# A change to a kernel

A Trainium2 kernel in raw Bass. Each change is traced through the code before it is run; then its result is given, and at the end why.

## The inputs

The reference program's inputs, by name, type and shape:

~~~text
r_bottom_output: float32 [512, 128]
ids: int32 [512, 26]
tbl_0: float32 [125000, 128]
tbl_1: float32 [1000, 128]
tbl_2: float32 [1000, 128]
tbl_3: float32 [12500, 128]
tbl_4: float32 [1000, 128]
tbl_5: float32 [1000, 128]
tbl_6: float32 [12500, 128]
tbl_7: float32 [1250, 128]
tbl_8: float32 [12500, 128]
tbl_9: float32 [12500, 128]
tbl_10: float32 [12500, 128]
tbl_11: float32 [1000, 128]
tbl_12: float32 [1250, 128]
tbl_13: float32 [1000, 128]
tbl_14: float32 [1000, 128]
tbl_15: float32 [12500, 128]
tbl_16: float32 [1000, 128]
tbl_17: float32 [12500, 128]
tbl_18: float32 [1250, 128]
tbl_19: float32 [12500, 128]
tbl_20: float32 [12500, 128]
tbl_21: float32 [1250, 128]
tbl_22: float32 [1000, 128]
tbl_23: float32 [1000, 128]
tbl_24: float32 [1000, 128]
tbl_25: float32 [1000, 128]
W_top1: float32 [479, 512]
b_top1: float32 [512]
W_top2: float32 [512, 256]
b_top2: float32 [256]
W_top3: float32 [256, 1]
~~~

## The kernel

This version passes the check below.

~~~python
import concourse.bass as bass
from concourse import mybir
from contextlib import ExitStack
BATCH, DIM, TABLES = 512, 128, 26
FEATURES = TABLES + 1
SLOTS = 32
TILE = 128
TILES = BATCH // TILE
HID1, HID2 = 512, 256
TURN = 4
STRIPS = 4
STRIP_ITEMS = TILE // STRIPS
BANDS = (FEATURES - 1) // 2
FIRSTS_PER_CHUNK = 9
CHUNKS = FEATURES // FIRSTS_PER_CHUNK
CHUNK_ROWS = FIRSTS_PER_CHUNK * BANDS
BIAS_ROW = CHUNK_ROWS
SMALL = [1, 2, 4, 5, 11, 13, 14, 16, 22, 23, 24, 25]
BIG = [7, 12]
BIG_COUPLES = [2]
PICKED = SMALL[:4] + BIG + SMALL[4:]
PICKS = len(PICKED)
COUPLES = PICKS // 2
GATHERED = [f for f in range(TABLES) if f not in PICKED]
ORDER = PICKED + GATHERED
SMALL_ROWS, BIG_ROWS = 1000, 1250
RPP, BIG_RPP = -(-SMALL_ROWS // 128), -(-BIG_ROWS // 128)
RAWS = 3
WARM_UP = 14
HALF = RPP // 2
FIRST_G = 1 + PICKS
TURNS = [list(range(i, min(i + TURN, FEATURES))) for i in range(FIRST_G, FEATURES, TURN)]
NT = len(TURNS)
def rpp(i):
    return BIG_RPP if i // 2 in BIG_COUPLES else RPP
def places(i):
    half = rpp(i) // 2
    return list(range(half, rpp(i))) + list(range(1, half)) + [0]
def dve_onehots(j):
    return sum((2 if k == 0 else 1) * (rpp(2 * k) - 1) for k in range(j))
def act_onehots(j):
    return sum(2 if k == 0 else 1 for k in range(j))
AFTER_PICK = {2: [(0, 0)], 3: [(0, 1)], 4: [(0, 2)], 6: [(1, 0)], 7: [(1, 1)], 8: [(1, 2)], 10: [(2, 0)], 11: [(2, 1)],
              13: [(2, 2)]}
TAIL_TURNS = [(3, 0), ("z", 0), (3, 1), ("z", 1), (3, 2), ("z", 2), ("z", 3)]
TURN_ORDER = [rows for i in range(PICKS) for rows in AFTER_PICK.get(i, [])] + TAIL_TURNS
PLACE = {what: n for n, what in enumerate(TURN_ORDER)}
BY_ACT = [n < len(TURN_ORDER) - len(TAIL_TURNS) for n in range(len(TURN_ORDER))]
COPIES = [BY_ACT[:n + 1].count(BY_ACT[n]) for n in range(len(TURN_ORDER))]
def dlrm_tower(nc, bottom_turned, ids, picked_ids, picked, tables, w1, w2, b2, w3, out):
    f32, f32r, i32 = mybir.dt.float32, mybir.dt.float32r, mybir.dt.int32
    ALU, ACT = mybir.AluOpType, mybir.ActivationFunctionType
    with ExitStack() as ctx:
        def sb(name, shape, dt=f32):
            return ctx.enter_context(nc.sbuf_tensor(name, shape, dt))
        def ps(name, shape):
            return ctx.enter_context(nc.psum_tensor(name, shape, f32))
        def sem(name):
            return ctx.enter_context(nc.semaphore(name))
        ids_all = sb("ids_all", [128, TILES, TABLES], i32)
        ids_wide = [sb(f"ids_wide{i}", [128, 2, BATCH], i32) for i in range(2)]
        row_int = sb("row_int", [128, RPP + BIG_RPP], i32)
        row_of = sb("row_of", [128, RPP + BIG_RPP])
        minus_row = sb("minus_row", [128, RPP + BIG_RPP])
        distance = sb("distance", [128, 2, BATCH])
        table_raw = [sb(f"table_raw{i}", [128, BIG_RPP, DIM]) for i in range(RAWS)]
        table_hi = [sb(f"table_hi{i}", [128, BIG_RPP, DIM], f32r) for i in range(2)]
        table_lo = [sb(f"table_lo{i}", [128, BIG_RPP, DIM], f32r) for i in range(2)]
        onehot = [sb(f"onehot{i}", [128, RPP, 2, BATCH], f32r) for i in range(2)]
        bottom_t = sb("bottom_t", [128, BATCH])
        rows = [sb(f"rows{i}", [128, FEATURES - FIRST_G, DIM]) for i in range(2)]
        features = sb("features", [128, BATCH // 2, FEATURES, 2])
        grams = sb("grams", [128, FEATURES - 1 + BANDS, SLOTS])
        bands = [sb(f"bands{i}", [128, CHUNKS, CHUNK_ROWS]) for i in range(2)]
        pairs = [sb(f"pairs{i}", [128, CHUNKS, TILE]) for i in range(2)]
        ident = sb("ident", [128, 128])
        with nc.sbuf_tensor("onehot_far", [128, BIG_RPP - RPP, 2, BATCH], f32r) as onehot_far:
            pass
        w1_sb = sb("w1_sb", [128, CHUNKS + 1, HID1])
        w2_sb = sb("w2_sb", [128, HID1 // 128, HID2])
        b2_sb = sb("b2_sb", [128, HID2 // 128])
        w3_sb = sb("w3_sb", [128, HID2 // 128])
        h1 = sb("h1", [128, HID1 // 128, TILE])
        h2 = sb("h2", [128, HID2 // 128, TILE])
        y_sb = distance[0:1, 0, :]
        turn_ps = [ps(f"turn_ps{i}", [128, TURN, TILE]) for i in range(2)]
        prod_ps = [ps(f"prod_ps{i}", [128, STRIP_ITEMS, SLOTS]) for i in range(2)]
        mlp_ps = [ps(f"mlp_ps{i}", [128, 4, TILE]) for i in range(2)]
        pick_ps = mlp_ps
        def first_row(i):
            return RPP if rpp(i) > RPP else 0
        def onehot_of(i, c):
            if c < RPP:
                return onehot[i // 2 % 2][:, c, :, :]
            return onehot_far[:, c - RPP, :, :]
        ids_in = sem("ids_in")
        first_wide_in = sem("first_wide_in")
        wide_in = [sem(f"wide_in{i}") for i in range(2)]
        first_half_in = sem("first_half_in")
        first_hi_ready = sem("first_hi_ready")
        first_lo_ready = sem("first_lo_ready")
        table_in = [sem(f"table_in{i}") for i in range(RAWS)]
        bottom_in = sem("bottom_in")
        w1_in = sem("w1_in")
        mlp_in = sem("mlp_in")
        rows_in = [[sem(f"rows_in{i}_{g}") for g in range(NT)] for i in range(2)]
        ident_zero = sem("ident_zero")
        ident_ready = sem("ident_ready")
        row_int_ready = sem("row_int_ready")
        row_of_ready = sem("row_of_ready")
        minus_row_ready = sem("minus_row_ready")
        distance_ready = sem("distance_ready")
        onehot_act = sem("onehot_act")
        hi_ready = sem("hi_ready")
        lo_ready = sem("lo_ready")
        onehot_ready = sem("onehot_ready")
        picked_done = sem("picked_done")
        picks_ready = sem("picks_ready")
        fills_ready = sem("fills_ready")
        warm_ready = sem("warm_ready")
        bottom_ready = sem("bottom_ready")
        turned = sem("turned")
        turn_dve = sem("turn_dve")
        turn_act = sem("turn_act")
        prods_done = sem("prods_done")
        grams_ready = sem("grams_ready")
        bands_ready = sem("bands_ready")
        h1_done = sem("h1_done")
        h1_ready = sem("h1_ready")
        h2_done = sem("h2_done")
        h2_ready = sem("h2_ready")
        y_done = sem("y_done")
        y_ready = sem("y_ready")
        out_done = sem("out_done")
        block = ctx.enter_context(nc.Block())
        @block.sync
        def _(sp):
            sp.dma_start(ids_all[:], ids).then_inc(ids_in, 16)
            sp.dma_start(table_raw[0][:, HALF:RPP, :], picked[0][:, HALF:RPP, :]).then_inc(first_half_in, 16)
            sp.dma_start(table_raw[0][:, 0:HALF, :], picked[0][:, 0:HALF, :]).then_inc(table_in[0], 16)
            sp.dma_start(ids_wide[0][:, 1, :], picked_ids[0][1].partition_broadcast(128)).then_inc(wide_in[0], 16)
            for i in range(1, PICKS):
                if i % 2 == 1 and i + 1 < PICKS:
                    j = (i + 1) // 2
                    if j >= 2:
                        sp.wait_ge(onehot_ready, dve_onehots(j - 1))
                        sp.wait_ge(distance_ready, act_onehots(j - 1))
                    sp.dma_start(ids_wide[j % 2][:], picked_ids[j].partition_broadcast(128)).then_inc(wide_in[j % 2], 16)
                if i >= RAWS:
                    sp.wait_ge(lo_ready, i - RAWS + 1)
                    sp.wait_ge(hi_ready, i - RAWS + 1)
                sp.dma_start(table_raw[i % RAWS][:, 0:rpp(i), :], picked[i]).then_inc(table_in[i % RAWS], 16)
                if i == 2:
                    sp.dma_start(bottom_t[:], bottom_turned).then_inc(bottom_in, 16)
            sp.wait_ge(picked_done, 2 * BIG_COUPLES[-1] + 2)
            for c in range(CHUNKS + 1):
                sp.dma_start(w1_sb[:, c, :], w1[128 * c:128 * c + 128, :]).then_inc(w1_in, 16)
            sp.dma_start(w2_sb[:], w2.rearrange("(c p) n -> p c n", p=128)).then_inc(mlp_in, 16)
            sp.dma_start(b2_sb[:], b2).then_inc(mlp_in, 16)
            sp.dma_start(w3_sb[:], w3).then_inc(mlp_in, 16)
            sp.wait_ge(y_ready, TILES)
            sp.dma_start(out.rearrange("b n -> n b"), y_sb).then_inc(out_done, 16)
            sp.wait_ge(out_done, 16)
        @block.gpsimd
        def _(pool):
            nc.gpsimd.iota(row_int[:, 0:RPP], pattern=[[1, RPP]], base=0, channel_multiplier=RPP
                           ).then_inc(row_int_ready, 1)
            nc.gpsimd.iota(row_int[:, RPP:], pattern=[[1, BIG_RPP]], base=0, channel_multiplier=BIG_RPP
                           ).then_inc(row_int_ready, 1)
            nc.gpsimd.memset(ident[:], 0.0).then_inc(ident_zero, 1)
            pool.wait_ge(ident_zero, 1)
            nc.gpsimd.affine_select(out=ident[:], in_=ident[:], compare_op=ALU.not_equal, fill=1.0, base=0,
                                    pattern=[[-1, 128]], channel_multiplier=1).then_inc(ident_ready, 1)
            pool.wait_ge(ids_in, 16)
            for t in range(TILES):
                for g, turn in enumerate(TURNS):
                    if t >= 2:
                        pool.wait_ge(turned, PLACE[(t - 2, g)] + 1)
                    for slot in turn:
                        table = ORDER[slot - 1]
                        nc.gpsimd.indirect_dma_start(
                            out=rows[t % 2][:, slot - FIRST_G, :], out_offset=None, in_=tables[table],
                            in_offset=bass.IndirectOffsetOnAxis(ap=ids_all[:, t, table:table + 1], axis=0),
                        ).then_inc(rows_in[t % 2][g], 16)
        def copy_turned(engine_copy, n):
            what, part = TURN_ORDER[n]
            if what == "z":
                return engine_copy(pairs[part % 2][0:CHUNK_ROWS, :, :], turn_ps[n % 2][0:CHUNK_ROWS, 0:CHUNKS, :])
            slots = TURNS[part]
            dst = features[:, bass.ts(what, TILE // 2), slots[0]:slots[-1] + 1, :].rearrange("p b f i -> p f b i")
            return engine_copy(dst, turn_ps[n % 2][:, 0:len(slots), :].rearrange("p f (b i) -> p f b i", i=2))
        @block.vector
        def _(dve):
            def low_half(i, begin, end):
                return nc.vector.tensor_tensor(table_lo[i % 2][:, begin:end, :], table_raw[i % RAWS][:, begin:end, :],
                                               table_hi[i % 2][:, begin:end, :].bitcast(f32), ALU.subtract)
            def pick_operands(i):
                j = i // 2
                if i == 0:
                    dve.wait_ge(first_wide_in, 16)
                elif i == 1 or i % 2 == 0:
                    dve.wait_ge(wide_in[j % 2], 16 * (j // 2 + 1))
                if i % 2 == 0 and j >= 2:
                    dve.wait_ge(picked_done, 2 * (j - 1))
                for c in places(i)[:-1]:
                    row = row_of[:, first_row(i) + c:first_row(i) + c + 1]
                    if j == 0:
                        nc.vector.tensor_scalar(onehot[0][:, c, i, :], ids_wide[0][:, i, :], row,
                                                None, ALU.is_equal).then_inc(onehot_ready, 1)
                    elif i % 2 == 0:
                        nc.vector.tensor_scalar(onehot_of(i, c), ids_wide[j % 2][:], row,
                                                None, ALU.is_equal).then_inc(onehot_ready, 1)
                if i == 0:
                    dve.wait_ge(first_half_in, 16)
                    dve.wait_ge(first_hi_ready, 1)
                    low_half(0, HALF, RPP).then_inc(first_lo_ready, 1)
                dve.wait_ge(table_in[i % RAWS], 16 * (i // RAWS + 1))
                dve.wait_ge(hi_ready, i + 1)
                if i >= 2:
                    dve.wait_ge(picked_done, i - 1)
                low_half(i, 0, HALF if i == 0 else rpp(i)).then_inc(lo_ready, 1)
            def turn_out(n):
                dve.wait_ge(turned, n + 1)
                copy_turned(nc.vector.tensor_copy, n).then_inc(turn_dve, 1)
            def grams_out(t):
                dve.wait_ge(prods_done, t + 1)
                by_second = prod_ps[t % 2][:].rearrange("p m c -> p c m")
                if t >= 1:
                    dve.wait_ge(bands_ready, 2 * t)
                nc.vector.transpose(grams[:, 0:FEATURES - 1, :], by_second[:, 1:FEATURES, :]
                                    ).then_inc(grams_ready, 1)
                nc.vector.transpose(grams[:, FEATURES - 1:, :], by_second[:, 0:BANDS, :]
                                    ).then_inc(grams_ready, 1)
            nc.vector.memset(h1[:, 0, :], 0.0).then_inc(warm_ready, 1)
            dve.wait_ge(row_int_ready, 2)
            nc.vector.tensor_copy(row_of[:], row_int[:]).then_inc(row_of_ready, 1)
            for i in range(2):
                nc.vector.memset(pairs[i][96:128, :, :], 1.0).then_inc(fills_ready, 1)
                nc.vector.memset(prod_ps[i][:], 0.0).then_inc(fills_ready, 1)
            dve.wait_ge(row_of_ready, 1)
            for i in range(PICKS):
                pick_operands(i)
            dve.wait_ge(fills_ready, 4)
            grams_out(0)
            turn_out(PLACE[(3, 0)])
            turn_out(PLACE[("z", 0)])
            grams_out(1)
            turn_out(PLACE[(3, 1)])
            turn_out(PLACE[("z", 1)])
            grams_out(2)
            turn_out(PLACE[(3, 2)])
            turn_out(PLACE[("z", 2)])
            grams_out(3)
            turn_out(PLACE[("z", 3)])
        @block.scalar
        def _(act):
            def table_high(i):
                j = i // 2
                minus = minus_row[:, first_row(i):first_row(i) + 1]
                if i == 0:
                    act.wait_ge(first_wide_in, 16)
                elif i == 1 or i % 2 == 0:
                    act.wait_ge(wide_in[j % 2], 16 * (j // 2 + 1))
                if i % 2 == 0 and j >= 1:
                    act.wait_ge(onehot_act, act_onehots(j))
                if j == 0:
                    nc.scalar.activation(distance[:, i, :], ids_wide[0][:, i, :], ACT.Abs, bias=minus
                                         ).then_inc(distance_ready, 1)
                elif i % 2 == 0:
                    nc.scalar.activation(distance[:], ids_wide[j % 2][:], ACT.Abs, bias=minus
                                         ).then_inc(distance_ready, 1)
                if i == 0:
                    act.wait_ge(first_half_in, 16)
                    nc.scalar.copy(table_hi[0][:, HALF:RPP, :], table_raw[0][:, HALF:RPP, :]
                                   ).then_inc(first_hi_ready, 1)
                act.wait_ge(table_in[i % RAWS], 16 * (i // RAWS + 1))
                if i >= 2:
                    act.wait_ge(picked_done, i - 1)
                end = HALF if i == 0 else rpp(i)
                nc.scalar.copy(table_hi[i % 2][:, 0:end, :], table_raw[i % RAWS][:, 0:end, :]).then_inc(hi_ready, 1)
                if j == 0:
                    act.wait_ge(distance_ready, i + 1)
                    nc.scalar.activation(onehot[0][:, 0, i, :], distance[:, i, :], ACT.Relu, bias=1.0, scale=-4.0
                                         ).then_inc(onehot_act, 1)
                elif i % 2 == 0:
                    act.wait_ge(distance_ready, act_onehots(j + 1))
                    if j >= 2:
                        act.wait_ge(picked_done, 2 * (j - 1))
                    nc.scalar.activation(onehot[j % 2][:, 0, :, :], distance[:], ACT.Relu, bias=1.0, scale=-4.0
                                         ).then_inc(onehot_act, 1)
            def pick_out(i):
                act.wait_ge(picked_done, i + 1)
                nc.scalar.copy(features[:, :, 1 + i, :],
                               pick_ps[i % 2][:].rearrange("p a (b i) -> p (a b) i", i=2)
                               ).then_inc(picks_ready, 1)
            def turn_out(n):
                act.wait_ge(turned, n + 1)
                copy_turned(nc.scalar.copy, n).then_inc(turn_act, 1)
            def bands_out(t):
                gram = grams[:]
                for half, (begin, end) in enumerate(((0, 1), (1, CHUNKS))):
                    act.wait_ge(grams_ready, 2 * t + half + 1)
                    band = bass.AP(gram.tensor, gram.offset + (SLOTS + 1) * FIRSTS_PER_CHUNK * begin,
                                   [gram.ap[0], [SLOTS + 1, FIRSTS_PER_CHUNK * (end - begin)], [SLOTS, BANDS]])
                    nc.scalar.copy(bands[t % 2][:, begin:end, :].rearrange("p q (f d) -> p (q f) d", d=BANDS), band
                                   ).then_inc(bands_ready, 1)
            def h1_out(t, bank):
                act.wait_ge(h1_done, 2 * t + bank + 1)
                nc.scalar.activation(h1[:, 2 * bank:2 * bank + 2, :], mlp_ps[bank][:, 0:2, :], ACT.Relu
                                     ).then_inc(h1_ready, 1)
            def h2_out(t, bank):
                act.wait_ge(h2_done, 2 * t + bank + 1)
                nc.scalar.activation(h2[:, bank, :], mlp_ps[bank][:, 2, :], ACT.Relu, bias=b2_sb[:, bank:bank + 1]
                                     ).then_inc(h2_ready, 1)
            def y_out(t):
                act.wait_ge(y_done, t + 1)
                nc.scalar.copy(y_sb[:, bass.ts(t, TILE)], mlp_ps[0][0:1, 3, :]).then_inc(y_ready, 1)
            act.dma_start(ids_wide[0][:, 0, :], picked_ids[0][0].partition_broadcast(128)).then_inc(first_wide_in, 16)
            act.wait_ge(row_int_ready, 2)
            nc.scalar.activation(minus_row[:], row_int[:], ACT.Copy, scale=-1.0).then_inc(minus_row_ready, 1)
            act.wait_ge(minus_row_ready, 1)
            for i in range(PICKS + 2):
                if i < PICKS:
                    table_high(i)
                if i == 3:
                    act.wait_ge(bottom_in, 16)
                    nc.scalar.copy(features[:, :, 0, :], bottom_t[:].rearrange("p (b i) -> p b i", i=2)).then_inc(bottom_ready, 1)
                for rows_of in AFTER_PICK.get(i - 2, []):
                    turn_out(PLACE[rows_of])
                if 1 <= i <= PICKS:
                    pick_out(i - 1)
            act.wait_ge(fills_ready, 4)
            act.wait_ge(mlp_in, 48)
            act.wait_ge(onehot_act, act_onehots(COUPLES))
            bands_out(0)
            bands_out(1)
            h1_out(0, 0)
            h1_out(0, 1)
            h2_out(0, 0)
            h2_out(0, 1)
            y_out(0)
            bands_out(2)
            h1_out(1, 0)
            h1_out(1, 1)
            h2_out(1, 0)
            h2_out(1, 1)
            y_out(1)
            bands_out(3)
            h1_out(2, 0)
            h1_out(2, 1)
            h2_out(2, 0)
            h2_out(2, 1)
            y_out(2)
            h1_out(3, 0)
            h1_out(3, 1)
            h2_out(3, 0)
            h2_out(3, 1)
            y_out(3)
        @block.tensor
        def _(pe):
            def pick(i):
                if i == 0:
                    pe.wait_ge(first_hi_ready, 1)
                else:
                    pe.wait_ge(hi_ready, i + 1)
                if i >= 2:
                    pe.wait_ge(picks_ready, i - 1)
                acc = pick_ps[i % 2][:].rearrange("p a b -> p (a b)")
                for n, c in enumerate(places(i)):
                    if i == 0 and n == HALF:
                        pe.wait_ge(hi_ready, 1)
                    before = dve_onehots(i // 2) + (RPP - 1 if i == 1 else 0)
                    if c == 0:
                        pe.wait_ge(onehot_act, i + 1 if i < 2 else act_onehots(i // 2 + 1))
                    elif i % 2 == 0 or i == 1:
                        pe.wait_ge(onehot_ready, before + n + 1)
                    nc.tensor.matmul(acc, table_hi[i % 2][:, c, :], onehot_of(i, c)[:, i % 2, :],
                                     start=(n == 0), stop=False)
                if i == 0:
                    pe.wait_ge(first_lo_ready, 1)
                else:
                    pe.wait_ge(lo_ready, i + 1)
                for n, c in enumerate(places(i)):
                    if i == 0 and n == HALF:
                        pe.wait_ge(lo_ready, 1)
                    last = nc.tensor.matmul(acc, table_lo[i % 2][:, c, :], onehot_of(i, c)[:, i % 2, :],
                                            start=False, stop=(n == rpp(i) - 1))
                last.then_inc(picked_done, 1)
            def copied(n):
                pe.wait_ge(turn_act if BY_ACT[n] else turn_dve, COPIES[n])
            def turn_bank_free(n):
                if n >= 2:
                    copied(n - 2)
            def turn(t, g):
                n = PLACE[(t, g)]
                pe.wait_ge(rows_in[t % 2][g], 16 * len(TURNS[g]) * (t // 2 + 1))
                turn_bank_free(n)
                for i, slot in enumerate(TURNS[g]):
                    last = nc.tensor.transpose(turn_ps[n % 2][:, i, :], rows[t % 2][:, slot - FIRST_G, :], ident[:])
                last.then_inc(turned, 1)
            def products(t, half):
                if half == 0:
                    for g in range(NT):
                        copied(PLACE[(t, g)])
                    if t >= 2:
                        pe.wait_ge(grams_ready, 2 * (t - 1))
                for m in range(STRIP_ITEMS // 2 * half, STRIP_ITEMS // 2 * (half + 1)):
                    for s in range(STRIPS):
                        b = TILE * t + STRIP_ITEMS * s + m
                        item = features[:, b // 2, :, b % 2]
                        last = nc.tensor.matmul(prod_ps[t % 2][32 * s:32 * s + FEATURES, m, 0:FEATURES],
                                                item, item, start=True, stop=True)
                if half == 1:
                    last.then_inc(prods_done, 1)
            def pairs_turn(t):
                n = PLACE[("z", t)]
                turn_bank_free(n)
                for q in range(CHUNKS):
                    if q < 2:
                        pe.wait_ge(bands_ready, 2 * t + q + 1)
                    last = nc.tensor.transpose(turn_ps[n % 2][0:CHUNK_ROWS, q, :], bands[t % 2][:, q, :], ident[:])
                last.then_inc(turned, 1)
            def layer1_units(t, n, c, start, stop):
                rhs = bottom_t[:, bass.ts(t, TILE)] if c == CHUNKS else pairs[t % 2][:, c, :]
                return nc.tensor.matmul(mlp_ps[n // 2][:, n % 2, :], w1_sb[:, c, 128 * n:128 * n + 128], rhs,
                                        start=start, stop=stop, skip_group_check=True)
            def layer1(t):
                for n in (2, 3, 0, 1):
                    if n == 0 and t >= 1:
                        pe.wait_ge(y_ready, t)
                    layer1_units(t, n, CHUNKS, n % 2 == 0, False)
                copied(PLACE[("z", t)])
                for n in range(4):
                    for c in range(CHUNKS):
                        last = layer1_units(t, n, c, False, c == CHUNKS - 1)
                    if n % 2 == 1:
                        last.then_inc(h1_done, 1)
            def layer2(t):
                for m in range(2):
                    for c in range(4):
                        if m == 0 and c % 2 == 0:
                            pe.wait_ge(h1_ready, 2 * t + c // 2 + 1)
                        last = nc.tensor.matmul(mlp_ps[m][:, 2, :], w2_sb[:, c, 128 * m:128 * m + 128], h1[:, c, :],
                                                start=(c == 0), stop=(c == 3))
                    last.then_inc(h2_done, 1)
            def layer3(t):
                for m in range(2):
                    pe.wait_ge(h2_ready, 2 * t + m + 1)
                    last = nc.tensor.matmul(mlp_ps[0][0:1, 3, :], w3_sb[:, m:m + 1], h2[:, m, :],
                                            start=(m == 0), stop=(m == 1))
                last.then_inc(y_done, 1)
            pe.wait_ge(warm_ready, 1)
            for _ in range(WARM_UP):
                nc.tensor.matmul(turn_ps[0][:, 0, :], h1[:, 0, :], h1[:, 0, :], start=True, stop=True)
            for i in range(PICKS):
                pick(i)
                for rows_of in AFTER_PICK.get(i, []):
                    if rows_of == (0, 0):
                        pe.wait_ge(ident_ready, 1)
                    turn(*rows_of)
            pe.wait_ge(fills_ready, 4)
            pe.wait_ge(bottom_ready, 1)
            pe.wait_ge(picks_ready, PICKS)
            products(0, 0)
            products(0, 1)
            turn(3, 0)
            products(1, 0)
            pairs_turn(0)
            products(1, 1)
            turn(3, 1)
            pe.wait_ge(w1_in, 16 * (CHUNKS + 1))
            pe.wait_ge(mlp_in, 48)
            layer1(0)
            products(2, 0)
            pairs_turn(1)
            layer2(0)
            layer3(0)
            products(2, 1)
            turn(3, 2)
            layer1(1)
            products(3, 0)
            pairs_turn(2)
            layer2(1)
            layer3(1)
            products(3, 1)
            layer1(2)
            pairs_turn(3)
            layer2(2)
            layer3(2)
            layer1(3)
            layer2(3)
            layer3(3)
_GATHERED = [f"tbl_{f}" for f in GATHERED]
def kernel(**inputs):
    import numpy as _np
    import concourse.bacc as _bacc
    from concourse import mybir as _mybir
    from concourse.bass_utils import run_bass_kernel_spmd as _run
    arrays = {n: _np.ascontiguousarray(inputs[n]) for n in ["W_top2"] + _GATHERED}
    arrays["bottom_turned"] = _np.ascontiguousarray(_np.asarray(inputs["r_bottom_output"]).T)
    for n in ("b_top2", "W_top3"):
        arrays[n] = _np.ascontiguousarray(_np.asarray(inputs[n]).reshape(HID2 // 128, 128).T)
    ids = _np.asarray(inputs["ids"])
    arrays["picked_ids"] = _np.ascontiguousarray(ids[:, PICKED].T).reshape(COUPLES, 2, BATCH)
    small = _np.zeros((len(SMALL), 128 * RPP, DIM), _np.float32)
    for i, f in enumerate(SMALL):
        small[i, :SMALL_ROWS] = _np.asarray(inputs[f"tbl_{f}"])
    arrays["picked_small"] = small.reshape(len(SMALL), 128, RPP, DIM)
    big = _np.zeros((len(BIG), 128 * BIG_RPP, DIM), _np.float32)
    for i, f in enumerate(BIG):
        big[i, :BIG_ROWS] = _np.asarray(inputs[f"tbl_{f}"])
    arrays["picked_big"] = big.reshape(len(BIG), 128, BIG_RPP, DIM)
    arrays["ids"] = _np.ascontiguousarray(ids.reshape(TILES, TILE, TABLES).transpose(1, 0, 2))
    w = _np.asarray(inputs["W_top1"])
    w1 = _np.zeros(((CHUNKS + 1) * 128, HID1), w.dtype)
    pair_row = _np.zeros((FEATURES, FEATURES), _np.int64)
    first, second = _np.triu_indices(FEATURES, k=1)
    pair_row[first, second] = pair_row[second, first] = _np.arange(len(first))
    feature = _np.array([0] + [1 + f for f in ORDER])
    one = _np.repeat(_np.arange(FEATURES), BANDS)
    other = (one + 1 + _np.tile(_np.arange(BANDS), FEATURES)) % FEATURES
    for q in range(CHUNKS):
        part = slice(CHUNK_ROWS * q, CHUNK_ROWS * (q + 1))
        w1[128 * q:128 * q + CHUNK_ROWS] = w[pair_row[feature[one[part]], feature[other[part]]]]
    w1[BIAS_ROW] = _np.asarray(inputs["b_top1"])
    w1[128 * CHUNKS:] = w[len(first):]
    arrays["W_top1"] = w1
    nc = _bacc.Bacc("TRN2", target_bir_lowering=False, num_devices=1)
    ap = {n: nc.dram_tensor(f"in_{n}_dram", a.shape, _mybir.dt.from_np(a.dtype), kind="ExternalInput").ap()
          for n, a in arrays.items()}
    out = nc.dram_tensor("out_0_dram", (BATCH, 1), _mybir.dt.float32, kind="ExternalOutput").ap()
    dlrm_tower(nc, ap["bottom_turned"], ap["ids"], ap["picked_ids"],
               [ap["picked_big"][BIG.index(f)] if f in BIG else ap["picked_small"][SMALL.index(f)] for f in PICKED],
               {f: ap[f"tbl_{f}"] for f in GATHERED}, ap["W_top1"], ap["W_top2"],
               ap["b_top2"], ap["W_top3"], out)
    r = _run(nc, [{f"in_{n}_dram": a for n, a in arrays.items()}], core_ids=[0])
    return r.results[0]["out_0_dram"]
~~~

## The check

Each version is built for the chip and then run in the instruction-level simulator with its race detector on. The run must end, and the outputs must be finite and agree with the reference within bounds. A version can fail by a data race, a semaphore race, a deadlock, NaN or inf, wrong values, a read of memory that it has not written, or a refusal by the build. The simulator fills memory that was never written with NaN and refuses most reads of bytes that still belong to an earlier tile.

## Change 1, to the kernel above

~~~diff
--- before.py
+++ after.py
@@ -82,7 +82,7 @@
         w3_sb = sb("w3_sb", [128, HID2 // 128])
         h1 = sb("h1", [128, HID1 // 128, TILE])
         h2 = sb("h2", [128, HID2 // 128, TILE])
-        y_sb = distance[0:1, 0, :]
+        y_sb = sb("y_sb", [128, TILES])
         turn_ps = [ps(f"turn_ps{i}", [128, TURN, TILE]) for i in range(2)]
         prod_ps = [ps(f"prod_ps{i}", [128, STRIP_ITEMS, SLOTS]) for i in range(2)]
         mlp_ps = [ps(f"mlp_ps{i}", [128, 4, TILE]) for i in range(2)]
@@ -158,9 +158,10 @@
             sp.dma_start(w2_sb[:], w2.rearrange("(c p) n -> p c n", p=128)).then_inc(mlp_in, 16)
             sp.dma_start(b2_sb[:], b2).then_inc(mlp_in, 16)
             sp.dma_start(w3_sb[:], w3).then_inc(mlp_in, 16)
-            sp.wait_ge(y_ready, TILES)
-            sp.dma_start(out.rearrange("b n -> n b"), y_sb).then_inc(out_done, 16)
-            sp.wait_ge(out_done, 16)
+            for t in range(TILES):
+                sp.wait_ge(y_ready, t + 1)
+                sp.dma_start(out[bass.ts(t, TILE), :], y_sb[:, t:t + 1]).then_inc(out_done, 16)
+            sp.wait_ge(out_done, 16 * TILES)
         @block.gpsimd
         def _(pool):
             nc.gpsimd.iota(row_int[:, 0:RPP], pattern=[[1, RPP]], base=0, channel_multiplier=RPP
@@ -305,16 +306,16 @@
                     nc.scalar.copy(bands[t % 2][:, begin:end, :].rearrange("p q (f d) -> p (q f) d", d=BANDS), band
                                    ).then_inc(bands_ready, 1)
             def h1_out(t, bank):
-                act.wait_ge(h1_done, 2 * t + bank + 1)
+                act.wait_ge(h1_done, 2 * t + (1 - bank) + 1)
                 nc.scalar.activation(h1[:, 2 * bank:2 * bank + 2, :], mlp_ps[bank][:, 0:2, :], ACT.Relu
                                      ).then_inc(h1_ready, 1)
             def h2_out(t, bank):
-                act.wait_ge(h2_done, 2 * t + bank + 1)
+                act.wait_ge(h2_done, 2 * t + (1 - bank) + 1)
                 nc.scalar.activation(h2[:, bank, :], mlp_ps[bank][:, 2, :], ACT.Relu, bias=b2_sb[:, bank:bank + 1]
                                      ).then_inc(h2_ready, 1)
             def y_out(t):
                 act.wait_ge(y_done, t + 1)
-                nc.scalar.copy(y_sb[:, bass.ts(t, TILE)], mlp_ps[0][0:1, 3, :]).then_inc(y_ready, 1)
+                nc.scalar.copy(y_sb[:, t:t + 1], mlp_ps[0][:, 3, 0:1]).then_inc(y_ready, 1)
             act.dma_start(ids_wide[0][:, 0, :], picked_ids[0][0].partition_broadcast(128)).then_inc(first_wide_in, 16)
             act.wait_ge(row_int_ready, 2)
             nc.scalar.activation(minus_row[:], row_int[:], ACT.Copy, scale=-1.0).then_inc(minus_row_ready, 1)
@@ -334,27 +335,27 @@
             act.wait_ge(onehot_act, act_onehots(COUPLES))
             bands_out(0)
             bands_out(1)
+            h1_out(0, 1)
             h1_out(0, 0)
-            h1_out(0, 1)
+            h2_out(0, 1)
             h2_out(0, 0)
-            h2_out(0, 1)
             y_out(0)
             bands_out(2)
+            h1_out(1, 1)
             h1_out(1, 0)
-            h1_out(1, 1)
+            h2_out(1, 1)
             h2_out(1, 0)
-            h2_out(1, 1)
             y_out(1)
             bands_out(3)
+            h1_out(2, 1)
             h1_out(2, 0)
-            h1_out(2, 1)
+            h2_out(2, 1)
             h2_out(2, 0)
-            h2_out(2, 1)
             y_out(2)
+            h1_out(3, 1)
             h1_out(3, 0)
-            h1_out(3, 1)
+            h2_out(3, 1)
             h2_out(3, 0)
-            h2_out(3, 1)
             y_out(3)
         @block.tensor
         def _(pe):
@@ -425,28 +426,31 @@
                 return nc.tensor.matmul(mlp_ps[n // 2][:, n % 2, :], w1_sb[:, c, 128 * n:128 * n + 128], rhs,
                                         start=start, stop=stop, skip_group_check=True)
             def layer1(t):
-                for n in (2, 3, 0, 1):
-                    if n == 0 and t >= 1:
+                for bank in (1, 0):
+                    if bank == 0 and t >= 1:
                         pe.wait_ge(y_ready, t)
-                    layer1_units(t, n, CHUNKS, n % 2 == 0, False)
-                copied(PLACE[("z", t)])
-                for n in range(4):
-                    for c in range(CHUNKS):
-                        last = layer1_units(t, n, c, False, c == CHUNKS - 1)
-                    if n % 2 == 1:
-                        last.then_inc(h1_done, 1)
+                    for n in (2 * bank, 2 * bank + 1):
+                        layer1_units(t, n, CHUNKS, n % 2 == 0, False)
+                    if bank == 1 and t >= 1:
+                        layer3(t - 1)
+                    if bank == 1:
+                        copied(PLACE[("z", t)])
+                    for n in (2 * bank, 2 * bank + 1):
+                        for c in range(CHUNKS):
+                            last = layer1_units(t, n, c, False, c == CHUNKS - 1)
+                    last.then_inc(h1_done, 1)
             def layer2(t):
-                for m in range(2):
-                    for c in range(4):
-                        if m == 0 and c % 2 == 0:
-                            pe.wait_ge(h1_ready, 2 * t + c // 2 + 1)
+                for m in (1, 0):
+                    for n, c in enumerate((2, 3, 0, 1)):
+                        if m == 1 and n % 2 == 0:
+                            pe.wait_ge(h1_ready, 2 * t + n // 2 + 1)
                         last = nc.tensor.matmul(mlp_ps[m][:, 2, :], w2_sb[:, c, 128 * m:128 * m + 128], h1[:, c, :],
-                                                start=(c == 0), stop=(c == 3))
+                                                start=(n == 0), stop=(n == 3))
                     last.then_inc(h2_done, 1)
             def layer3(t):
+                pe.wait_ge(h2_ready, 2 * t + 2)
                 for m in range(2):
-                    pe.wait_ge(h2_ready, 2 * t + m + 1)
-                    last = nc.tensor.matmul(mlp_ps[0][0:1, 3, :], w3_sb[:, m:m + 1], h2[:, m, :],
+                    last = nc.tensor.matmul(mlp_ps[0][:, 3, 0:1], h2[:, m, :], w3_sb[:, m:m + 1],
                                             start=(m == 0), stop=(m == 1))
                 last.then_inc(y_done, 1)
             pe.wait_ge(warm_ready, 1)
@@ -474,19 +478,16 @@
             products(2, 0)
             pairs_turn(1)
             layer2(0)
-            layer3(0)
             products(2, 1)
             turn(3, 2)
             layer1(1)
             products(3, 0)
             pairs_turn(2)
             layer2(1)
-            layer3(1)
             products(3, 1)
             layer1(2)
             pairs_turn(3)
             layer2(2)
-            layer3(2)
             layer1(3)
             layer2(3)
             layer3(3)
~~~

### Trace

1. The hunks in order.
 - `y_sb` becomes its own SBUF tensor [128, TILES], 16 bytes a partition, instead of a view of `distance`.
 - SP: one output DMA per tile on `y_ready >= t + 1`, from `y_sb[:, t:t + 1]` to `out[bass.ts(t, TILE), :]`; final wait `out_done >= 64`.
 - ACT `h1_out`, `h2_out`: thresholds use `1 - bank`; `y_out` copies `mlp_ps[0][:, 3, 0:1]` to a column.
 - ACT order: bank 1 before bank 0 in every tile.
 - PE `layer1`: bank 1 whole, then bank 0, with `layer3(t - 1)` inside bank 1's part; `layer2` takes m = 1 first and chunks 2, 3, 0, 1; `layer3` has h2 stationary and w3 moving, output [128, 1].
 - PE main sequence: `layer3(0..2)` calls removed, `layer3(3)` kept.

2. Space and shapes of `y_sb`. Growth is 16 bytes a partition, perhaps padded. Is the total near the limit? The large tensors per partition in bytes: ids_all 4·26·4 = 416; ids_wide 2·4096 = 8192; RPP = 8, BIG_RPP = 10, so row_int, row_of, minus_row 72 each = 216; distance 4096; table_raw 3·5120 = 15360; table_hi 10240; table_lo 10240; onehot 2·8·2·512·4 = 65536; bottom_t 2048.
 GATHERED has 26 − 14 = 12 tables, FIRST_G = 15, FEATURES − 15 = 12, so rows 2·6144 = 12288; features 256·27·2·4 = 55296; grams (26 + 13)·32·4 = 4992; bands 2·3·117·4 = 2808; pairs 2·3·128·4 = 3072; ident 512.
 Then w1_sb 4·512·4 = 8192; w2_sb 4096; b2_sb 8; w3_sb 8; h1 2048; h2 1024. `onehot_far` (8192) is released at once and overlaps the w1_sb onward region. Running sum up to ident: 416 + 8192 + 216 + 4096 + 15360 + 20480 + 65536 + 2048 + 12288 + 55296 + 4992 + 2808 + 3072 + 512 = 195312. Adding 15376 gives 210688, plus 16 is 210704. The usable space is about 208 KiB, about 212,800 bytes. The margin is about 2,100 bytes; a tensor of 16 bytes, even padded to 32 or 128, fits.

3. Does `y_sb` land inside `onehot_far`'s bytes? `onehot_far` takes 8192 bytes from where w1_sb starts, and w1_sb alone is 8192. y_sb lies after h2, past that range. SP also waits `picked_done >= 6` before loading w1. No new aliasing; the old alias of y_sb on `distance` is gone.

4. Output DMA. `out` is (512, 1); the slice is [128, 1] in DRAM, and the source is [128, 1] in SBUF. Shapes agree, with 4-byte runs. Item order: `b = TILE * t + STRIP_ITEMS * s + m` in products, and partition p of the y column must be item p of the tile. That depends on h2's free index, which is the item index within TILE, as before; with h2 stationary, the output partition is h2's column. So row 128t + p receives item p.
 Does each DMA read a completed column? `y_ready` is incremented by ACT's copy itself, and SP waits t + 1. ACT is one in-order producer, so count t + 1 means copy t complete. Four DMAs share `out_done`, but the only wait is for 64, the full sum of all four, so no partial count can satisfy it. ACT writing column t + 1 while DMA t reads column t touches different bytes.

5. `layer3` operands. `matmul(mlp_ps[0][:, 3, 0:1], h2[:, m, :], w3_sb[:, m:m + 1])`: lhsT is [K=128, M=128], rhs is [128, 1], out [128, 1], all f32. The product is h2ᵀ w3, summed over m, the same scalar per item. fp32 with N = 1 is legal: the float32r restriction does not arise, since these are plain f32. Output is at column 384 of bank `mlp_ps[0]`, 4-byte aligned. `y_out` reads [128, 1] from PSUM and writes [128, 1] SBUF: same partitions, legal.

6. PSUM layout. Each `mlp_ps[i]` is 4·128 fp32 = 2 KiB, one bank. turn_ps 2 banks; prod_ps 32·32·4 = 4 KiB, two banks each, 4 banks; mlp 2: eight banks in all. Bank 0 of mlp holds layer1 units 0, 1 (columns 0–255), layer2 m = 0 (256–383), layer3 (384). Bank 1 holds units 2, 3 and layer2 m = 1.

7. Accumulation bits in `layer1`. For bank 1: n = 2 has `start` True, clears the bank's bits; n = 3 has start False, finds clear bits, overwrites. Then `layer3(t - 1)` runs on bank 0 and does not touch bank 1. Then chunks 0..2 of n = 2, 3 accumulate. For bank 0: n = 0 start clears, n = 1 overwrites, then both accumulate. No other start in that bank falls between, since `layer3` finishes before bank 0's part begins. Does `layer3(t - 1)`'s start in bank 0 destroy an open group? At that moment bank 0 holds layer1(t − 1) and layer2(t − 1) m = 0, both closed and, by `h2_ready >= 2(t - 1) + 2`, both read. Nothing is lost.

8. The wait placement in `layer1(t)`, t = 1. Bank 1: iteration one, `bank == 0` false; units n = 2, 3 are issued without a wait. They overwrite bank 1, columns 0–255, and clear the bits of all of bank 1.
 Question: has ACT finished reading bank 1 of the previous tile? Its last readers are `h1_out(0, 1)` (columns 0–255) and `h2_out(0, 1)` (column block 2). h1: PE's `layer2(0)` waited for `h1_ready >= 1` and `>= 2`, so both h1 reads are complete. h2: `h2_out(0, 1)` reads `mlp_ps[1][:, 2, :]`, waiting on h2_done 1.
 In the new code `layer3(0)`, which carries `wait_ge(h2_ready, 2 * t + 2)`, comes after the bank-1 units of layer1(1) are issued. Before the change, `layer3(0)` preceded `layer1(1)` with waits on h2_ready 1 and 2, which ordered ACT's read of bank 1 before those writes.

9. Is there another ordering between `layer2(0)` and `layer1(1)`? The PE sequence is `layer2(0)`, `products(2, 1)`, `turn(3, 2)`, `layer1(1)`.
 `products(2, 1)`: half 1, so no waits, and it increments prods_done.
 `turn(3, 2)`: n = PLACE[(3, 2)]. AFTER_PICK holds 9 entries, so TAIL starts at 9: (3,0) = 9, z0 = 10, (3,1) = 11, z1 = 12, (3,2) = 13, z2 = 14, z3 = 15. It waits for `rows_in` (Pool's DMA) and `copied(11)`, which is on DVE: `turn_dve >= 3`. DVE's `turn_out(11)` waits on `turned >= 12` and earlier on `grams_out(1)`, which waits `bands_ready >= 2` (bands_out(0)). Neither depends on `h2_out(0, 1)`: ACT runs `h1_out(0,1), h1_out(0,0), h2_out(0,1)` after bands_out(1).
 So no semaphore in that stretch carries ACT's completion of `h2_out(0, 1)`. `layer1(1)`'s bank-1 matmul can start while ACT is reading or yet to read `mlp_ps[1][:, 2, :]`.

10. Do the bytes overlap? `h2_out(0, 1)` reads columns 256–383 of the bank, the layer1 units write columns 0–127 and 128–255. Bytes are disjoint, but the bank and all four quadrants are the same. The Trainium skill (PSUM) says that a TensorE write and a ScalarE read on one bank × quadrant at once raise `PSUM_COLLISION`, disjoint columns included. This check counts a PSUM bank conflict among data races.
 By time: after layer2's m = 1 group, PE issues four m = 0 fp32 matmuls, then 64 products and up to four transposes before reaching layer1(1). ACT's read would likely be over in that simulated time for t = 1. A happens-before detector nevertheless asks for an order, and none exists.

11. Later tiles. t = 2: `layer2(1)`, `products(3, 1)`, `layer1(2)`: again no wait; products half 1 has none. t = 3: `layer2(2)` is followed directly by `layer1(3)`. Its m = 1 group increments h2_done, four m = 0 matmuls follow, then the bank-1 units write bank 1. ACT needs to see h2_done, start and read 128 columns: about 190 ns + 107 ns by the Trainium skill (ScalarE), plus a pointer bias. Four fp32 matmuls of 128 columns take at least 4·56 ns warm. The overlap in time is plausible here even if not at t = 1.

12. The remaining semaphores. `h1_done`: PE increments bank 1 first, value 2t + 1, then bank 0, 2t + 2; `h1_out(t, 1)` waits 2t + 1, `h1_out(t, 0)` 2t + 2: consistent. `h1_ready`: bank 1 first; layer2's n = 0 (c = 2) waits 2t + 1, n = 2 (c = 0) waits 2t + 2: consistent. `h2_done` likewise. `layer3` waits 2t + 2, both.
 h1 overwritten by `h1_out(t + 1, 1)` after h1_done 2(t + 1) + 1, issued after layer2(t) on PE, in order: fine. h2 overwritten by `h2_out(t + 1, …)` follows layer3(t). 

13. Deadlock. `layer1(1)`, bank 0, waits `y_ready >= 1`; y_out(0) waits y_done 1, incremented by `layer3(0)`, issued earlier in bank 1's part. ACT order: h2_out(0,·), y_out(0), bands_out(2), h1_out(1, 1). PE's `copied(z1)` is on DVE (n = 12), whose z1 was issued by pairs_turn(1) before layer2(0). bands_out(2) needs grams_out(2), which needs prods_done 3 from products(2, 1), before layer1(1). `pairs_turn(2)` comes after `layer1(1)`. No cycle.

14. Weighing. Values, shapes, counts and space close. The fault is step 8: the bank-1 start matmuls of `layer1(t)`, t ≥ 1, are ordered by nothing after `h2_out(t - 1, 1)`, which reads the same PSUM bank, because `wait_ge(h2_ready, 2 * t + 2)` moved behind them. The expected failure is a PSUM bank conflict, reported as a race. The remaining doubt is whether the detector works by bank or by bytes and timing, since the columns are disjoint.

Verdict before the run: it fails with a data race (chance of passing: 24 in 100).

### Result

The version failed with a data race.

~~~text
PsumBankConflict: PSUM bank conflict (core 0): PE WRITE(mlp_ps1) and the earlier Activation READ(mlp_ps1) both use PSUM bank 7, partitions 0-31, and nothing orders them: the earlier instruction is Activation instruction #64 and engine PE is only synchronized with Activation instructions through #63.
Prior Instruction I-608 : ACT Activation wait:S[h2_done]>=1 out=[dt.float32@h2_set+128:[[256, 128], [1, 128]]] in=[dt.float32@mlp_ps1_set+256:[[512, 128], [1, 128]], dt.float32@b2_sb_set+1:[[2, 128], [1, 1]], 1, 0] func=ActivationFunctionType.Relu  update:S[h2_ready]++1
Current Instruction I-1523 :  PE Matmult out=[dt.float32@mlp_ps1_set:[[512, 128], [1, 128]]] in=[dt.float32@bottom_t_set+128:[[512, 128], [1, 128]], dt.float32@w1_sb_set+1792:[[2048, 128], [1, 128]]] start_tensor_calc=True stop_tensor_calc=False tile_size=(128, 128) tile_position=(0, 0) 
~~~

## Trying a fix

Step 8 found it. I-1523 is `layer1(1)`'s n = 2 start matmul (w1_sb+1792, bottom_t+128); I-608 is `h2_out(0, 1)`, ACT #64, while PE is synchronized only through #63. The repair must wait for `h2_ready` 2t - 1 before the bank-1 units; `layer3` can stay where it is.

~~~diff
--- before.py
+++ after.py
@@ -427,4 +427,6 @@
                                         start=start, stop=stop, skip_group_check=True)
             def layer1(t):
+                if t >= 1:
+                    pe.wait_ge(h2_ready, 2 * t - 1)
                 for bank in (1, 0):
                     if bank == 0 and t >= 1:
~~~

`h2_out(t - 1, 1)` is the first of its pair, so count 2t - 1 covers bank 1's last read. Bank 0 stays covered by `h2_ready` 2t and `y_ready` t. The awaited copy needs only `layer2(t - 1)` and earlier PE work, so no cycle forms, and no space is added. The remaining risk is a hidden fault in the new [128, 1] `layer3` output or its four DMAs, whose shapes and counts appear consistent. Chance of passing: 92 in 100.

The patched version passed the check.

The run confirms the cause: with `pe.wait_ge(h2_ready, 2 * t - 1)` ahead of bank 1's units the check reports no further fault, though the patched version was not run on a chip. The patch cures the fault with the order that bank 1 needs. It gives up only the overlap of those units with `h2_out(t - 1, 1)`; the rest of the change stays, and the code shows no other place to mend.

## Why change 1 failed

The deciding rule, from the message and the PSUM page of the Trainium skill, is that accesses of two different engines need an order per bank and 32-partition quadrant, whichever columns are touched. Before the change, `layer3(t - 1)` stood ahead of `layer1(t)`, and its waits on `h2_ready` protected the bank. On a chip, overlapping accesses raise `PSUM_COLLISION` and can return wrong data.

The trace in hindsight. The verdict before the run was right. Step 8 decided it, by noticing that the wait on `h2_ready` now comes after the bank-1 units, and step 9 confirmed it by finding no other order through `turn(3, 2)`. The space sum of 210704 bytes against about 212,800 recounts. The first result settles the doubt in step 14: the check objects by bank and by missing order, despite disjoint columns. The time estimates in steps 10 and 11 are guesses that nothing settles. The pass of the patched version also bears out steps 12 and 13 on the counts and the absence of a deadlock.

To carry over. When a consumer call is moved later in a queue to overlap work, list the waits it carried and check which accesses in that queue now precede them: against another engine's accesses, PSUM by bank and 32-partition quadrant and not by column.
